# A change to a kernel

A Trainium2 kernel in raw Bass for eight cores. Each change is traced through the code before it is run; then its result is given, and at the end why.

## The inputs

The reference program's inputs, by name, type and shape, before any split over the cores:

~~~text
L0_attn_x: float32 [1, 8192, 2048]
L0_attn_Wq: float32 [2048, 2048]
L0_attn_Wk: float32 [512, 2048]
L0_attn_Wv: float32 [512, 2048]
L0_attn_Wo: float32 [2048, 2048]
L0_ffn_W_router: float32 [2048, 8]
L0_ffn_W_gate: float32 [2048, 5504]
L0_ffn_W_up: float32 [2048, 5504]
L0_ffn_W_down: float32 [5504, 2048]
L0_ffn_sA_gate: float32 [2048, 8]
L0_ffn_sB_gate: float32 [8, 5504]
L0_ffn_sA_up: float32 [2048, 8]
L0_ffn_sB_up: float32 [8, 5504]
L0_ffn_sA_down: float32 [5504, 8]
L0_ffn_sB_down: float32 [8, 2048]
L0_ffn_A_gate: float32 [8, 2048, 8]
L0_ffn_B_gate: float32 [8, 8, 5504]
L0_ffn_A_up: float32 [8, 2048, 8]
L0_ffn_B_up: float32 [8, 8, 5504]
L0_ffn_A_down: float32 [8, 5504, 8]
L0_ffn_B_down: float32 [8, 8, 2048]
L0_ffn_expert_bias: float32 [8]
~~~

## The kernel

This version passes the check below. Parts that the changes do not touch are left out, as marked.

~~~python
import numpy as np
import ml_dtypes
from contextlib import ExitStack
import concourse.bass as bass
import concourse.mybir as mybir
from concourse.bass_utils import run_bass_kernel_spmd
F32 = mybir.dt.float32
F16 = mybir.dt.float16
BF16 = mybir.dt.bfloat16
AF = mybir.ActivationFunctionType
ALU = mybir.AluOpType
AX = mybir.AxisListType
BF = ml_dtypes.bfloat16
D = 2048
NT = 8192
NCORE = 8
TPC = NT // NCORE
NMY = TPC // 128
NH = 16
NKV = 4
HD = 128
DFF = 5504
NDFF = DFF // 128
NCB = D // 128
NBLK = NT // 512
NKJ = NKV * NBLK
QG = [(0, 0), (0, 1), (1, 0), (3, 0), (2, 0)]
NQJ = 4 * len(QG)
NJ = NKJ + NQJ
NU = 2 * NH
GS = [3] * 10 + [2] + [3] * 10 + [2]
G0 = [sum(GS[:g]) for g in range(len(GS))]
NG = len(GS)
NTOT = NU * NG
NP = 6
NCH = 11
AJ = ([(w, 4 * b + t) for w in "kv" for b in range(2) for t in range(4)]
      + [(w, 4 * b + t) for b in range(2, NBLK) for w in "kv" for t in range(4)]
      + [("q", NKJ + q) for q in range(NQJ)])
AN = {job: n for n, job in enumerate(AJ)}
HJ = [(p, t) for p in range(2, 8) for t in range(4)]
HU = list(range(8)) + list(range(9, 25))
HG = {g: 2 if g == 10 else 1 for g in range(3, 18)}
HG0 = {g: 2 if g in (8, 10, 12) else 1 for g in range(5, 18)}
RMS_EPS = float(np.finfo(np.float32).eps)
LN_EPS = 1e-5
SCALE = HD ** -0.5
SHIFT = -5.0
CONST = 8320
KC = 10368
KSQ = KC + 4096
MBE = KSQ + 2048
SVB = MBE + 8192
VTMP = SVB + 2048
QST = VTMP + 2048
VNST = QST + 2048
XS = VNST + 1024
XT = XS + 8192
WK = XT + 6 * 4096
WV = WK + 16384
KTR = WV + 16384
VR = KTR + 65536
VNT = WV + 8192
ACCB = XS
YT3 = ACCB + 3 * 3072
PB = YT3 + 8192
C_SM = XS - 1024
X2A = ACCB
X20 = WK + 16384
C_TOK = X2A + 8192
X2B = PB
XN2B = PB + 8192
SGB = XN2B + 4096
HIDB = KTR
HIDC = VR
XN2T = KTR + 32768
RUP = VR + 32768
VBG = RUP + NCB * 152 * 2
VBU = VR + 49152
VBD = VBU + DFF * 2
WGU = [KC, X2A, KC + 8192]
WDP = [XN2B, XS - 1024 - 4096, YT3, YT3 + 4096, RUP, RUP + 4096, RUP + 8192, RUP + 12288, KC, KC + 8192, X2A]
X2R = [XN2T + NMY * 1536 * 2, X2B, VBU]
GU = [(0, 0), (1, 0), (2, 0), (0, 1), (1, 1), (2, 1)] + [(n, nh) for n in range(3, NDFF) for nh in range(2)]
NGU = len(GU)
class Tally:
    def __init__(self):
        self.n = 0
    def up(self):
        self.n += 1
        return 1
def build():
    nc = bass.Bass("TRN2", target_bir_lowering=False, dynamic_dma_scratch_size=8192)
    xT = nc.dram_tensor("xT", [NBLK, 128, NCB * 512], F32, kind="ExternalInput").ap()
    x_my = nc.dram_tensor("x_my", [TPC, D], F32, kind="ExternalInput").ap()
    wq_g = nc.dram_tensor("wq_g", [4, 128, 4 * D], F32, kind="ExternalInput").ap()
    wk_r = nc.dram_tensor("wk_r", [128, NCB * 512], F32, kind="ExternalInput").ap()
    wv_r = nc.dram_tensor("wv_r", [128, NCB * 512], F32, kind="ExternalInput").ap()
    woT = nc.dram_tensor("woT", [D, D], F32, kind="ExternalInput").ap()
    wg_r = nc.dram_tensor("wg_r", [NDFF, 128, D], F32, kind="ExternalInput").ap()
    wu_r = nc.dram_tensor("wu_r", [NDFF, 128, D], F32, kind="ExternalInput").ap()
    wd_r = nc.dram_tensor("wd_r", [4, 128, NDFF * 512], F32, kind="ExternalInput").ap()
    rup = nc.dram_tensor("rup", [128, NCB * 152], F32, kind="ExternalInput").ap()
    vbg = nc.dram_tensor("vbg", [72, DFF], F32, kind="ExternalInput").ap()
    vbu = nc.dram_tensor("vbu", [72, DFF], F32, kind="ExternalInput").ap()
    udn = nc.dram_tensor("udn", [128, NDFF * 72], F32, kind="ExternalInput").ap()
    vbd = nc.dram_tensor("vbd", [72, D], F32, kind="ExternalInput").ap()
    ebias = nc.dram_tensor("ebias", [128, 8], F32, kind="ExternalInput").ap()
    eye = nc.dram_tensor("eye", [128, 128], BF16, kind="ExternalInput").ap()
    out = nc.dram_tensor("out", [TPC, D], F32, kind="ExternalOutput").ap()
    qtd = nc.dram_tensor("qtd", [TPC, D], BF16, kind="Internal").ap()
    kd = nc.dram_tensor("kd", [NT, 512], BF16, kind="Internal").ap()
    x2d = nc.dram_tensor("x2d", [TPC, D], F32, kind="Internal").ap()
    ctx = ExitStack()
    def at(name, shape, dt, off):
        return nc.alloc_sbuf_tensor_at(name, shape, dt, offset=off)
    def ps(st, name, shape, dt):
        return st.enter_context(nc.psum_tensor(name, shape, dt))
    def sem(name):
        return ctx.enter_context(nc.semaphore(name))
    bump = [CONST]
    def small(name, shape, dt, size):
        t = at(name, shape, dt, bump[0])
        bump[0] += (size + 31) // 32 * 32
        assert bump[0] <= KC
        return t
# ... lines 127 to 143 left out
    ebias_sb = small("ebias_sb", [128, 8], F32, 32)
    kc = [at(f"kc{i}", [128, 512], F32, o) for i, o in enumerate([KC, KC + 2048, MBE])]
    ksq = [at(f"ksq{i}", [128, 512], BF16, KSQ + 1024 * i) for i in range(2)]
    khat = [at(f"khat{i}", [128, 512], BF16, MBE + 2048 + 1024 * i) for i in range(4)]
# ... lines 148 to 154 left out
    xsq = [at(f"xsq{i}", [128, 1024], BF16, KTR + 16384 + 4096 + 2048 * i) for i in range(2)]
    xt = [at(f"xt{i}", [128, 2048], BF16, o) for i, o in enumerate(
        [XT + 8192, XT + 12288, XT + 16384, XT + 20480, XT, XT + 4096, XS, XS + 4096])]
    wk_sb = at("wk_sb", [128, NCB * 512], BF16, WK)
    wv_sb = at("wv_sb", [128, NCB * 512], BF16, WV)
    wq_sb = [at(f"wq{i}", [128, 4 * D], BF16, o) for i, o in enumerate([KTR + 32768, KTR + 49152, WK, KTR + 16384])]
    vnT_sb = at("vnT_sb", [128, NKV * TPC], BF16, VNT)
    KT_sb = at("KT_sb", [128, NKV * NT], BF16, KTR)
# ... lines 163 to 168 left out
    P_sb = [at(f"P{i}", [128, 1536], BF16, PB + 3072 * i if i < 5 else QST) for i in range(NP)]
    yT = [at(f"yT{k}", [128, 4 * TPC], BF16, o) for k, o in enumerate([WK, WK + 8192, VR + 24576, YT3])]
    wo_sb = [at(f"wo{h}", [128, D], BF16, o + 4096 * (h % 4))
             for h, o in zip(range(NH), [KTR] * 4 + [VR] * 4 + [KTR + 16384] * 4 + [VR + 16384] * 2 + [XS - 8192] * 2)]
# ... lines 173 to 181 left out
    nmC = [at(f"nmC{i}", [128, 1], F32, C_SM + 352 + 32 * i) for i in range(2)]
    e8 = at("e8", [128, 8], F32, C_SM + 416)
    sc8 = at("sc8", [128, 8], F32, C_SM + 448)
    bi8 = at("bi8", [128, 8], F32, C_SM + 480)
# ... lines 186 to 199 left out
    hid = ([at(f"hid{n}", [128, TPC], BF16, WK + 2048 * n) for n in range(12)]
           + [at(f"hid{n}", [128, TPC], BF16, HIDB + 2048 * (n - 12)) for n in range(12, 28)]
           + [at(f"hid{n}", [128, TPC], BF16, HIDC + 2048 * (n - 28)) for n in range(28, NDFF)])
    wg_sb = [at(f"wg{i}", [128, D], BF16, o) for i, o in enumerate(WGU)]
    wu_sb = [at(f"wu{i}", [128, D], BF16, o + 4096) for i, o in enumerate(WGU)]
    udn_sb = at("udn_sb", [128, NDFF * 72], BF16, X2B)
    sg = [at(f"sg{i}", [128, 512], BF16, SGB + 1024 * i) for i in range(3)]
    wd_sb = [at(f"wdc{i}", [128, 2048], BF16, o) for i, o in enumerate(WDP)]
    ffn = at("ffn", [128, NMY * 1536], BF16, XN2T)
    x2r = [at(f"x2r{i}", [128, D], F32, o) for i, o in enumerate(X2R)]
    bnE = at("bnE", [128, NMY * 24], F32, C_SM)
    mvE = at("mvE", [128, 2], F32, C_SM + 768)
# ... lines 212 to 228 left out
    pC0 = ExitStack()
    T0f = ps(pC0, "T0f", [128, 512], F32)
    pC0.close()
    T0b = ps(pC, "T0b", [128, 1024], BF16)
# ... lines 233 to 278 left out
    vbd_in, udn_in = sem("vbd_in"), sem("udn_in")
    rt_done, e8_done, tok_done = sem("rt_done"), sem("e8_done"), sem("tok_done")
    wt_done, tw_done = sem("wt_done"), sem("tw_done")
    wg_in, wu_in = [sem(f"wg_in{i}") for i in range(3)], [sem(f"wu_in{i}") for i in range(3)]
# ... lines 283 to 292 left out
    def xt_at(b, cb):
        p = 4 * b + cb // 4
        return xt[p % 8][:, (cb % 4) * 512:(cb % 4 + 1) * 512]
    def v_tile(t):
        return V_sb[:, :].rearrange("p (k t d) -> p k t d", k=NKV, t=NT // 128)[:, :, t, :]
    def four(ap):
        return ap.rearrange("p (k d) -> p k d", k=4)
    def adds(n):
        u, g = divmod(n, NG)
        return u * (NG - 1) + (max(g - 1, 1) if g else 0)
    def two(ap):
        return ap.rearrange("p (k d) -> p k d", k=2)
    def half_block(b, hh):
        return two(xt[(4 * b + hh // 2) % 8][:, (hh % 2) * 1024:(hh % 2 + 1) * 1024])
    def pair(w, j, cb):
        return w[:, j * 4096 + cb * 256:j * 4096 + (cb + 1) * 256]
    def q_group(w, cb):
        return w[:, :].rearrange("p (k c d) -> p k c d", k=2, c=NCB)[:, :, cb, :]
    def x_own(i):
        b = i // 4 if i < NKJ else 14 + QG[(i - NKJ) // 4][1]
        return evb[b % 2][:, i % 4:i % 4 + 1]
    def tokens(t):
        return slice(t * 128, (t + 1) * 128)
    def sync(s):
        s.dma_start(out=eye_sb[:, :], in_=eye).then_inc(c_in, 16)
        s.dma_start(out=ebias_sb[:, :], in_=ebias).then_inc(c_in, 16)
        def store_k(i):
            s.wait_ge(kh_done, i + 1)
            s.dma_start(out=kd[i * 128:(i + 1) * 128, :], in_=khat[i % 4][:, :]).then_inc(k_st[i % 4], 16)
        def turn_k(h, r0, rows):
            s.dma_start_transpose(out=KT_sb[:, h * NT + r0:h * NT + r0 + rows].unsqueeze(1),
                                  in_=kd[r0:r0 + rows, h * 128:(h + 1) * 128]).then_inc(kt_in[h], 16)
        def turn_block(b):
            for j in range(4):
                s.wait_ge(k_st[j], 16 * (b + 1))
            turn_k(0, b * 512, 512)
        def store_group(q):
            grp, part = QG[q // 4]
            i = NKJ + q
            s.wait_ge(kh_done, i + 1)
            s.dma_start(out=qtd[part * 512 + (q % 4) * 128:part * 512 + (q % 4 + 1) * 128, grp * 512:(grp + 1) * 512],
                        in_=khat[i % 4][:, :]).then_inc(k_st[i % 4], 16)
        def load_q(u):
            h, part = divmod(u, 2)
            if (h // 4, part) in QG:
                for j in range(4):
                    s.wait_ge(k_st[j], 16 * (NBLK + QG.index((h // 4, part)) + 1))
            else:
                for i in range(2):
                    s.wait_ge(hq_st[i], 16 * 2 * (h // 2 - 1))
            s.dma_start_transpose(out=qth[u % 4][:, :].unsqueeze(1),
                                  in_=qtd[part * 512:(part + 1) * 512, h * 128:(h + 1) * 128]).then_inc(qth_in[u % 4], 16)
        def store_q(k):
            p, t = HJ[k]
            s.wait_ge(hh_done, k + 1)
            s.dma_start(out=qtd[512 + t * 128:640 + t * 128, p * 256:(p + 1) * 256], in_=qhb[k % 2][:, :]).then_inc(hq_st[k % 2], 16)
        for i in range(NKJ):
            store_k(i)
            if i % 4 == 1 and i >= 4:
                turn_block(i // 4 - 1)
        for q in range(NQJ):
# ... lines 354 to 379 left out
        for t in range(NMY):
            s.wait_ge(x2c_done, 4 * (t + 1))
            s.dma_start(out=x2d[tokens(t), :], in_=x2[t % 2][:, :]).then_inc(x2_st[t % 2], 16)
            if t + 2 < NMY:
                s.dma_start(out=xr[t % 2][:, :], in_=x_my[tokens(t + 2), :]).then_inc(xr_in[t % 2], 16)
        s.wait_ge(u_done, NGU)
        s.wait_ge(t2_done, NGU)
        for i in range(2):
            s.wait_ge(x2_st[i], 16 * (NMY // 2))
# ... lines 389 to 403 left out
    def gpsimd(g):
        g.memset(mhalf[:, :], -0.5)
        def xt_piece(p):
            b, k = divmod(p, 4)
            if p >= 8:
                if k < 3:
                    g.wait_ge(xt_free, 3 * (b - 2) + k + 1)
                else:
                    g.wait_ge(v_done, 4 * (b - 2) + 4)
            g.dma_start(out=xt[p % 8][:, :], in_=xT[b, :, k * 2048:(k + 1) * 2048]).then_inc(xt_in[p % 8], 16)
        def query_weights(grp, c):
            g.dma_start(out=wq_sb[grp][:, c * 2048:(c + 1) * 2048],
                        in_=wq_g[grp, :, c * 2048:(c + 1) * 2048]).then_inc(wq_in[grp], 16)
# ... lines 417 to 423 left out
        for p in range(8, 4 * NBLK):
            xt_piece(p)
            b = p // 4
            if p % 4 == 3 and 6 <= b < 14:
                query_weights((b - 6) // 4, (b - 6) % 4)
        g.wait_ge(sv_done, NBLK)
# ... lines 430 to 435 left out
        def then(ins):
            ins.then_inc(pool_seq, gp.up())
            g.wait_ge(pool_seq, gp.n)
        def hidden_hat(k):
# ... lines 440 to 451 left out
        def hidden_weights(p):
            if p >= 6:
                g.wait_ge(hj_done, 4 * (p - 3))
            for c in range(2):
                o = (p % 2) * 4096 + c * 2048
                g.dma_start(out=wqb[p % 2][:, c * 2048:(c + 1) * 2048], in_=wq_g[p // 2, :, o:o + 2048]).then_inc(hw_in[p % 2], 16)
        def out_weights(h):
            if h < 4 or h >= 14:
                g.wait_ge(hj_done, len(HJ))
            g.dma_start(out=wo_sb[h][:, :], in_=woT[tokens(h), :]).then_inc(wo_in[h // 4], 16)
# ... lines 462 to 480 left out
        for n in range(NDFF):
# ... lines 482 to 487 left out
            else:
                g.wait_ge(u_done, GU.index((n - 3, 1)) + 1)
            g.dma_start(out=wg_sb[n % 3][:, :], in_=wg_r[n]).then_inc(wg_in[n % 3], 16)
            g.dma_start(out=wu_sb[n % 3][:, :], in_=wu_r[n]).then_inc(wu_in[n % 3], 16)
# ... lines 492 to 495 left out
        for n in range(4 * NCH):
# ... lines 497 to 500 left out
            elif n == 4:
                g.wait_ge(u_done, NGU)
            elif n >= NCH:
                g.wait_ge(dch_done, n - NCH + 1)
            g.dma_start(out=wd_sb[n % NCH][:, 0:size], in_=wd_r[j, :, c * 2048:c * 2048 + size]).then_inc(wd_in[n % NCH], 16)
    def vector(v):
        dv = Tally()
        def step(ins):
            ins.then_inc(dve_seq, dv.up())
            v.wait_ge(dve_seq, dv.n)
        def x_add(b, hh):
            p = 4 * b + hh // 2
            v.wait_ge(xt_in[p % 8], 16 * (p // 8 + 1))
            s = two(sx[:, :])
            if hh == 1:
                if b >= 1:
                    v.wait_ge(sv_done, b)
                v.tensor_tensor(s, half_block(b, 0), half_block(b, 1), ALU.add).then_inc(sx_done, 1)
            else:
                v.wait_ge(sx_done, 8 * b + hh - 1)
                v.tensor_tensor(s, s, half_block(b, hh), ALU.add).then_inc(sx_done, 1)
        def q_add(b, hh):
            s = two(sq[:, :])
            v.wait_ge(xq_done, 8 * b + hh + 1)
            if hh == 1:
                v.tensor_tensor(s, two(xsq[0][:, :]), two(xsq[1][:, :]), ALU.add).then_inc(sq_sum, 1)
            else:
                v.wait_ge(sq_sum, 8 * b + hh - 1)
                v.tensor_tensor(s, s, two(xsq[hh % 2][:, :]), ALU.add).then_inc(sq_sum, 1)
        def fold(b):
            s = two(sx[:, :])
            v.wait_ge(sx_done, 8 * b + 7)
            v.tensor_tensor(s[:, 0, :], s[:, 0, :], s[:, 1, :], ALU.add).then_inc(sx_done, 1)
            s = two(sq[:, :])
            v.wait_ge(sq_sum, 8 * b + 7)
            v.tensor_tensor(s[:, 0, :], s[:, 0, :], s[:, 1, :], ALU.add).then_inc(sq_sum, 1)
        def stats(b):
            v.wait_ge(sv_done, b + 1)
            m = mv[b % 2]
            step(v.tensor_scalar(m[:, :], ssp[1][:, 0:8], 1.0 / D, None, ALU.mult))
            step(v.tensor_tensor(msq[:, :], m[:, 0:4], m[:, 0:4], ALU.mult))
            step(v.tensor_tensor(m[:, 4:8], m[:, 4:8], msq[:, :], ALU.subtract))
            v.tensor_scalar(evb[b % 2][:, :], m[:, 4:8], LN_EPS, RMS_EPS, ALU.add, ALU.mult).then_inc(var_done, 1)
        def neg_mean(b):
            v.wait_ge(rs_done, b + 1)
            v.scalar_tensor_tensor(nmr[b % 2][:, :], mv[b % 2][:, 0:4], -1.0, rr[b % 2][:, :],
                                   ALU.mult, ALU.mult).then_inc(nm_done, 1)
        def centre(i):
            b, c = divmod(i, 4)
            v.wait_ge(kq_done, i + 1)
            if i == 0:
                v.wait_ge(skn_done, 1)
            if c == 0:
                v.wait_ge(var_done, b + 1)
            if i >= 3:
                v.wait_ge(kh_done, i - 2)
            v.scalar_tensor_tensor(kc[i % 3][:, :], skn[:, :], mv[b % 2][:, c:c + 1], accp[AN["k", i] % 5][:, :],
                                   ALU.mult, ALU.add).then_inc(kc_done, 1)
        def reduce(i):
            v.wait_ge(sq_done, i + 1)
            if i >= 2:
                v.wait_ge(rk_done, i - 1)
            v.tensor_reduce(kss[i % 2][:, :], four(ksq[i % 2][:, :]), AX.X, ALU.add).then_inc(red_done, 1)
        def hat(i):
            v.wait_ge(rk_done, i + 1)
            if i >= 4:
                v.wait_ge(k_st[i % 4], 16 * (i // 4))
            src = kc[i % 3] if i < NKJ or i >= NJ - 3 else accp[AN["q", i] % 5]
            v.tensor_tensor(four(khat[i % 4][:, :]), four(src[:, :]), krk[i % 2][:, :].unsqueeze(2).to_broadcast([128, 4, 128]),
                            ALU.mult).then_inc(kh_done, 1)
        def own_centre(s, k):
            t = xt[(56 + 4 * s + k) % 8]
            if k == 0:
                v.wait_ge(mbh_done, s + 1)
                v.wait_ge(v_done, 4 * (15 + s))
            v.tensor_tensor(four(t[:, :]), four(t[:, :]), mbh[:, :].unsqueeze(1).to_broadcast([128, 4, 512]),
                            ALU.subtract).then_inc(xc_done, 1)
        def values_out(b, t):
            v.wait_ge(v_done, 4 * b + t + 1)
            v.wait_ge(vt_done, 4 * b + t + 1)
            v.scalar_tensor_tensor(v_tile(4 * b + t), four(accp[AN["v", 4 * b + t] % 5][:, :]), rr[b % 2][:, t:t + 1],
                                   four(vtmp[t % 2][:, :]), ALU.mult, ALU.add).then_inc(ve_done, 1)
        v.memset(onesb[:, :], 1.0)
        v.memset(onesh[:, :], 1.0).then_inc(ones_done, 1)
        def adds_of(b, h0, h1):
            for hh in range(h0, h1):
                x_add(b, hh)
                q_add(b, hh)
# ... lines 589 to 680 left out
        for q in range(NQJ):
# ... lines 682 to 685 left out
            if q >= 1:
                hat(i - 1)
            if q % 2 == 0 and 1 <= q // 2 <= NMY:
                t = q // 2 - 1
                v.wait_ge(vrs_done, t + 1)
                if t >= 1:
                    v.wait_ge(vtr_done, t)
                v.tensor_tensor(four(vnst[:, :]), v_tile(56 + t), vr4[:, :].unsqueeze(2).to_broadcast([128, 4, 128]),
                                ALU.mult).then_inc(vn_done, 1)
            if q % 2 == 1 and q // 2 < NMY:
                v.wait_ge(vsq_done, q // 2 + 1)
                step(v.tensor_reduce(vs4[:, :], four(vsq[:, :]), AX.X, ALU.add))
                v.tensor_scalar(vs4[:, :], vs4[:, :], 1e-24, None, ALU.max).then_inc(vred_done, 1)
            reduce(i)
            if q % 2 == 1 and 1 <= q // 2 <= NMY:
                t = q // 2 - 1
                v.wait_ge(vtr_done, t + 1)
# ... lines 703 to 718 left out
        def join(u, part):
            a = accs[u % 2]
            v.wait_ge(add_done, adds((u + 1) * NG))
            if part == 1:
                v.wait_ge(join_done, 2 * u + 1)
            v.tensor_tensor(a[:, 0:512], a[:, 0:512], a[:, (1 + part) * 512:(2 + part) * 512], ALU.add).then_inc(join_done, 1)
        def take_y(u):
            v.wait_ge(pv_done, (u + 1) * NG)
            v.tensor_copy(ysb[u % 2][:, :], yps[u % 2][:, :]).then_inc(ysb_done, 1)
        def vn_of(u):
            return vnT_sb[:, (u // 8) * TPC + (u % 2) * 512:(u // 8) * TPC + (u % 2 + 1) * 512]
        def product(u):
            v.wait_ge(ysb_done, u + 1)
            v.tensor_tensor(prod[:, :], ysb[u % 2][:, :], vn_of(u), ALU.mult).then_inc(prod_done, 1)
        def correct(u):
            v.wait_ge(dot_done, u + 1)
            if u == 0:
                for j in range(2):
                    v.wait_ge(k_st[j], 16 * (NJ // 4))
            v.tensor_tensor(corr[:, :], yps[u % 2][:, :], vn_of(u), ALU.mult).then_inc(corr_done, 1)
        def subtract(u):
            v.wait_ge(corr_done, u + 1)
            v.tensor_tensor(ysb[u % 2][:, :], ysb[u % 2][:, :], corr[:, :], ALU.subtract).then_inc(sub_done, 1)
        def take_sums(u):
            v.wait_ge(rsum_done, u + 1)
            v.tensor_copy(rsm[:, :], yps[u % 2][:, :]).then_inc(rsm_done, 1)
        def invert(u, part):
            r = rsm[:, part * 256:(part + 1) * 256]
            v.wait_ge(rsm_done, u + 1)
            v.reciprocal(r, r).then_inc(rec_done, 1)
        def divide(u):
            h, qb = divmod(u, 2)
            v.wait_ge(rec_done, 2 * u + 2)
            v.wait_ge(sub_done, u + 1)
            v.tensor_tensor(yT[h // 4][:, (h % 4) * TPC + qb * 512:(h % 4) * TPC + (qb + 1) * 512],
                            ysb[u % 2][:, :], rsm[:, :], ALU.mult).then_inc(yT_done, 1)
        def hidden_out(k):
            u = HU[k]
            v.wait_ge(hj_done, k + 1)
            if k >= 1:
                v.wait_ge(hh_done, k)
            v.tensor_copy(qraw[:, :], yps[(u + 1) % 2][:, 0:256]).then_inc(hr_done, 1)
        def hidden_reduce(k):
            v.wait_ge(hs_done, k + 1)
            v.tensor_reduce(hss[:, :], two(qsq[:, :]), AX.X, ALU.add).then_inc(hss_done, 1)
        for n in range(NTOT):
            u, g = divmod(n, NG)
            accumulate(n)
            if u >= 1:
# ... lines 768 to 775 left out
                if g == 20:
                    take_sums(u - 1)
            if g == 16 and u in HU:
                hidden_out(HU.index(u))
            if g == 19 and u in HU:
                hidden_reduce(HU.index(u))
            if u >= 2:
# ... lines 783 to 803 left out
        divide(NU - 1)
        def moments_wo(t):
            for c in range(4):
                v.wait_ge(wo_done, 2 * t + c // 2 + 1)
                ins = v.bn_stats(bnC[0][:, c * 6:(c + 1) * 6], wop[(2 * t + c // 2) % 3][:, (c % 2) * 512:(c % 2 + 1) * 512])
            step(ins)
            v.bn_aggr(mvC[0][:, :], bnC[0][:, :]).then_inc(cv_done, 1)
            v.wait_ge(cr_done, 2 * t + 1)
            v.scalar_tensor_tensor(nmC[0][:, :], mvC[0][:, 0:1], -1.0, rC[0][:, :], ALU.mult, ALU.mult).then_inc(cn_done, 1)
        def residual(t):
            v.wait_ge(xr_in[t % 2], 16 * (t // 2 + 1))
            for c in range(4):
                part = slice(c * 512, (c + 1) * 512)
                v.wait_ge(ce_done, 4 * t + c + 1)
                v.tensor_tensor(x2[t % 2][:, part], x2[t % 2][:, part], xr[t % 2][:, part], ALU.add).then_inc(x2c_done, 1)
            for c in range(4):
                v.wait_ge(x2c_done, 4 * t + c + 1)
                ins = v.bn_stats(bnC[1][:, c * 6:(c + 1) * 6], x2[t % 2][:, c * 512:(c + 1) * 512])
            step(ins)
            v.bn_aggr(mvC[1][:, :], bnC[1][:, :]).then_inc(cv_done, 1)
            v.wait_ge(cr_done, 2 * t + 2)
            v.scalar_tensor_tensor(nmC[1][:, :], mvC[1][:, 0:1], -1.0, rC[1][:, :], ALU.mult, ALU.mult).then_inc(cn_done, 1)
        def route(t):
            v.wait_ge(e8_done, t + 1)
            step(v.tensor_scalar(e8[:, :], e8[:, :], 1.0, None, ALU.add))
            step(v.reciprocal(sc8[:, :], e8[:, :]))
            step(v.tensor_tensor(bi8[:, :], sc8[:, :], ebias_sb[:, :], ALU.add))
            step(v.tensor_reduce(rst[:, 0:1], bi8[:, :], AX.X, ALU.max))
            step(v.tensor_scalar(mk8[:, :], bi8[:, :], rst[:, 0:1], None, ALU.is_equal))
            step(v.scalar_tensor_tensor(mk8[:, :], mk8[:, :], -1e30, bi8[:, :], ALU.mult, ALU.add))
            step(v.tensor_reduce(rst[:, 1:2], mk8[:, :], AX.X, ALU.max))
            step(v.tensor_scalar(mk8[:, :], bi8[:, :], rst[:, 1:2], None, ALU.is_ge))
            step(v.tensor_tensor(mk8[:, :], mk8[:, :], sc8[:, :], ALU.mult))
            step(v.tensor_reduce(rst[:, 2:3], mk8[:, :], AX.X, ALU.add))
            step(v.tensor_scalar(rst[:, 2:3], rst[:, 2:3], 1e-8, 8.0, ALU.add, ALU.mult))
            step(v.reciprocal(rst[:, 3:4], rst[:, 2:3]))
            step(v.tensor_scalar(w72f[:, 8:72].rearrange("p (e r) -> p e r", e=8),
                                 mk8[:, :].unsqueeze(2).to_broadcast([128, 8, 8]), rst[:, 3:4], None, ALU.mult))
            if t >= 1:
                v.wait_ge(wt_done, t)
            v.tensor_tensor(tok[:, 0:144].rearrange("p (c r) -> p c r", c=2),
                            T0f[:, 8:152].rearrange("p (c r) -> p c r", c=2),
                            w72f[:, :].unsqueeze(1).to_broadcast([128, 2, 72]), ALU.mult)
            v.tensor_copy(tok[:, 144:216], w72f[:, :]).then_inc(tok_done, 1)
        def place_factors(t):
            v.wait_ge(wt_done, t + 1)
            v.tensor_copy(tgu[:, :].rearrange("p (c q) -> p c q", c=3)[:, :, tokens(t)],
                          T1b[0:72, 0:384].rearrange("p (c q) -> p c q", c=3)).then_inc(tw_done, 1)
        step(v.memset(w72f[:, 0:8], 0.125))
        for s in range(NMY + 2):
            if 1 <= s <= NMY:
                moments_wo(s - 1)
                residual(s - 1)
            if s >= 2:
                route(s - 2)
                place_factors(s - 2)
        for i, (n, nh) in enumerate(GU):
            v.wait_ge(u_done, i + 1)
            v.wait_ge(silu_done, i + 1)
            if n == 8 and nh == 0:
                v.wait_ge(x2_st[0], 16 * (NMY // 2))
            v.tensor_tensor(hid[n][:, nh * 512:(nh + 1) * 512], sg[i % 3][:, :], gup[(i + 1) % 3][:, 512:1024],
                            ALU.mult).then_inc(hid_done, 1)
        for nh in range(2):
            v.wait_ge(t2_done, NGU - 1 + nh)
            part = slice(nh * 512, (nh + 1) * 512)
            v.tensor_tensor(t2s[:, part], t2p[0:72, part], tgu[:, 2 * TPC + nh * 512:2 * TPC + (nh + 1) * 512],
                            ALU.mult).then_inc(t2s_done, 1)
        for j in range(3):
            for q in range(NMY):
                v.wait_ge(q_done, j * NMY + q + 1)
                v.bn_stats(bnE[:, q * 24 + j * 6:q * 24 + (j + 1) * 6], ops[q][:, :]).then_inc(eb_done, 1)
        for t in range(NMY):
            v.wait_ge(q_done, 3 * NMY + t + 1)
            v.bn_stats(bnE[:, t * 24 + 18:t * 24 + 24], ops[t][:, :]).then_inc(eb_done, 1)
            v.wait_ge(eb_done, 3 * NMY + t + 1)
            v.bn_aggr(mvE[:, :], bnE[:, t * 24:(t + 1) * 24]).then_inc(eva_done, 1)
            v.wait_ge(er_done, t + 1)
            v.scalar_tensor_tensor(nmE[:, :], mvE[:, 0:1], -1.0, rE[:, :], ALU.mult, ALU.mult).then_inc(en_done, 1)
            x = x2r[t % 3]
            if t == NMY - 1:
                for c in range(4):
                    part = slice(c * 512, (c + 1) * 512)
                    v.wait_ge(xm_done, t + 1 + c)
                    v.tensor_tensor(x[:, part], x[:, part], x2r[2][:, part], ALU.add).then_inc(out_done, 1)
# ... lines 889 to 893 left out
    def scalar(a):
        ac = Tally()
        def rsqrt(dst, tmp, src, eps):
            a.activation(tmp, src, AF.Ln, bias=eps).then_inc(act_seq, ac.up())
            a.wait_ge(act_seq, ac.n)
            return a.activation(dst, tmp, AF.Exp, scale=-0.5)
        def x_square(b, hh):
            p = 4 * b + hh // 2
            a.wait_ge(xt_in[p % 8], 16 * (p // 8 + 1))
            if hh >= 2:
                a.wait_ge(sq_sum, 8 * b + max(hh - 2, 1))
            elif b >= 1:
                a.wait_ge(sq_sum, 8 * b)
            a.activation(two(xsq[hh % 2][:, :]), half_block(b, hh), AF.Square).then_inc(xq_done, 1)
        def x_rstd(b):
            a.wait_ge(var_done, b + 1)
            rsqrt(rr[b % 2][:, :], lnv[:, :], mv[b % 2][:, 4:8], LN_EPS).then_inc(rs_done, 1)
        def own_mean(s):
            a.wait_ge(sm_done, s + 1)
            if s == 1:
                a.wait_ge(xc_done, 4)
            a.activation(mbh[:, :], misc[:, :], AF.Copy, scale=1.0 / D).then_inc(mbh_done, 1)
        def square(i):
            if i < NKJ:
# ... lines 918 to 930 left out
        def k_rstd(i):
            a.wait_ge(red_done, i + 1)
            if i >= 2:
                a.wait_ge(kh_done, i - 1)
            a.activation(krk[i % 2][:, :], kss[i % 2][:, :], AF.Ln, bias=x_own(i), scale=1.0 / HD).then_inc(act_seq, ac.up())
            a.wait_ge(act_seq, ac.n)
            a.activation(krk[i % 2][:, :], krk[i % 2][:, :], AF.Exp, scale=-0.5).then_inc(rk_done, 1)
        def v_mean(b, t):
            n = 4 * b + t
            if t == 0:
                a.wait_ge(nm_done, b + 1)
            if n >= 2:
                a.wait_ge(ve_done, n - 1)
            a.activation(vtmp[t % 2][:, :], svb[:, :], AF.Copy, scale=nmr[b % 2][:, t:t + 1]).then_inc(vt_done, 1)
        for hh in range(8):
            x_square(0, hh)
        a.wait_ge(sk_done, 1)
        a.activation(skn[:, :], ssp[0][:, :], AF.Copy, scale=-1.0).then_inc(skn_done, 1)
        x_rstd(0)
        square(0)
# ... lines 951 to 1016 left out
        for q in range(NQJ):
# ... lines 1018 to 1020 left out
            t = q // 2
            if t < NMY and q % 2 == 0:
                if t == 0:
                    a.wait_ge(ve_done, 4 * NBLK)
                else:
                    a.wait_ge(vred_done, t)
                a.activation(four(vsq[:, :]), v_tile(56 + t), AF.Square).then_inc(vsq_done, 1)
            if t < NMY and q % 2 == 1:
                a.wait_ge(vred_done, t + 1)
                if t >= 1:
                    a.wait_ge(vn_done, t)
                rsqrt(vr4[:, :], lnv[:, :], vs4[:, :], 0.0).then_inc(vrs_done, 1)
        for n in range(NTOT):
            w = GS[n % NG] * 512
            a.wait_ge(s_done, n + 1)
            if n >= NP:
                a.wait_ge(pv_done, n - NP + 1)
                a.wait_ge(add_done, adds(n - NP + 1))
            a.activation(P_sb[n % NP][:, 0:w], S_ps[(n + 1) % 2][:, 0:w], AF.Exp, scale=SCALE, bias=SHIFT).then_inc(e_done, 1)
            if n == 1:
                k_rstd(NJ - 1)
        def chain(t):
            a.wait_ge(cv_done, 2 * t + 1)
            rsqrt(rC[0][:, :], lnC[:, :], mvC[0][:, 1:2], LN_EPS).then_inc(cr_done, 1)
            a.wait_ge(cn_done, 2 * t + 1)
            if t >= 2:
                a.wait_ge(x2_st[t % 2], 16 * (t // 2))
            for c in range(4):
                a.activation(x2[t % 2][:, c * 512:(c + 1) * 512],
                             wop[(2 * t + c // 2) % 3][:, (c % 2) * 512:(c % 2 + 1) * 512],
                             AF.Identity, scale=rC[0][:, :], bias=nmC[0][:, :]).then_inc(ce_done, 1)
        def normal(t):
            a.wait_ge(cv_done, 2 * t + 2)
            rsqrt(rC[1][:, :], lnC[:, :], mvC[1][:, 1:2], LN_EPS).then_inc(cr_done, 1)
            a.wait_ge(cn_done, 2 * t + 2)
            if t >= 2:
                a.wait_ge(tr_done, 2 * (t - 1))
            a.activation(xn2[t % 2][:, :], x2[t % 2][:, :], AF.Identity, scale=rC[1][:, :],
                         bias=nmC[1][:, :]).then_inc(xn2_done, 1)
        def place_xT(t):
            for r, T in enumerate((T0b, T1b)):
                a.wait_ge(tr_done, 2 * t + r + 1)
                a.activation(xn2T[:, :].rearrange("p (c q) -> p c q", c=NCB)[:, r * 8:(r + 1) * 8, tokens(t)],
                             T[:, :].rearrange("p (c q) -> p c q", c=8), AF.Copy).then_inc(xnT_done, 1)
        for s in range(NMY + 2):
            if s >= 2:
                place_xT(s - 2)
            if 1 <= s <= NMY:
                chain(s - 1)
            if s >= 2:
                a.wait_ge(rt_done, s - 1)
                if s >= 3:
                    a.wait_ge(tok_done, s - 2)
                a.activation(e8[:, :], T0f[:, 0:8], AF.Exp, scale=-1.0).then_inc(e8_done, 1)
            if 1 <= s <= NMY:
                normal(s - 1)
        for i in range(NGU):
            a.wait_ge(g_done, i + 1)
            if i >= 3:
                a.wait_ge(hid_done, i - 2)
            a.activation(sg[i % 3][:, :], gup[(i + 1) % 3][:, 0:512], AF.Silu).then_inc(silu_done, 1)
        for j in range(3):
            for q in range(NMY):
                a.wait_ge(eb_done, j * NMY + q + 1)
                a.activation(ffn[:, q * 1536 + j * 512:q * 1536 + (j + 1) * 512], ops[q][:, :], AF.Copy).then_inc(ev_done, 1)
        for t in range(NMY):
            a.wait_ge(eva_done, t + 1)
            if t >= 1:
                a.wait_ge(out_done, t)
            rsqrt(rE[:, :], lnE[:, :], mvE[:, 1:2], LN_EPS).then_inc(er_done, 1)
            a.wait_ge(en_done, t + 1)
            a.wait_ge(x2r_in[t % 3], 16 * (t // 3 + 1))
            if t == NMY - 1:
                a.wait_ge(out_st[2], 32)
                for c in range(4):
                    src = ffn[:, t * 1536 + c * 512:t * 1536 + (c + 1) * 512] if c < 3 else ops[t][:, :]
                    a.activation(x2r[2][:, c * 512:(c + 1) * 512], src, AF.Identity, scale=rE[:, :],
                                 bias=nmE[:, :]).then_inc(xm_done, 1)
                break
            a.activation(x2r[t % 3][:, :], x2r[t % 3][:, :], AF.Identity, bias=nmE[:, :]).then_inc(xm_done, 1)
    def tensor(te):
        def acc_free(n):
            if n < 5:
                return
            what, i = AJ[n - 5]
            if what == "k":
                te.wait_ge(kc_done, i + 1)
            elif what == "v":
                te.wait_ge(ve_done, i + 1)
            else:
                te.wait_ge(kh_done, i + 1)
        def xt_wait(b, k):
            p = 4 * b + k
            te.wait_ge(xt_in[p % 8], 16 * (p // 8 + 1))
        def key_product(b, t, cb):
            n = AN["k", 4 * b + t]
            mm = te.matmul(accp[n % 5][:, :], xt_at(b, cb)[:, tokens(t)], wk_sb[:, cb * 512:(cb + 1) * 512],
                           start=(cb == 0), stop=(cb == NCB - 1))
            if cb == NCB - 1:
                mm.then_inc(kq_done, 1)
# ... lines 1121 to 1135 left out
        def value_block(b):
            for cb in range(NCB):
                if b == 0 and cb % 4 == 0:
                    te.wait_ge(wv_in[cb // 4], 16)
                for t in range(4):
# ... lines 1141 to 1145 left out
                    if cb == NCB - 1:
                        mm.then_inc(v_done, 1)
                if cb % 4 == 3 and cb < NCB - 1:
                    mm.then_inc(xt_free, 1)
                if b == 0:
# ... lines 1151 to 1176 left out
        for b in range(2, NBLK):
            for t in range(4):
                acc_free(AN["k", 4 * b + t])
                for cb in range(NCB):
                    if t == 0 and cb % 4 == 0:
                        xt_wait(b, cb // 4)
                    key_product(b, t, cb)
                    if t == 0 and cb == 11:
                        x_sums(b)
            value_block(b)
        for q in range(NQJ):
# ... lines 1188 to 1197 left out
            for cb in range(NCB):
                mm = te.matmul(accp[n % 5][:, :], xt_at(14 + part, cb)[:, tokens(q % 4)], q_group(wq_sb[grp], cb),
                               start=(cb == 0), stop=(cb == NCB - 1))
                if cb == 3 and q % 2 == 0 and 2 <= q // 2 < NMY + 2:
                    t = q // 2 - 2
                    te.wait_ge(vn_done, t + 1)
# ... lines 1204 to 1211 left out
        def scores(n):
# ... lines 1213 to 1220 left out
            else:
                te.wait_ge(e_done, n - 1)
            if g == 0 and u % 8 == 0:
                te.wait_ge(kt_in[kvh], 16 * (4 if kvh else NBLK))
            if g == 0:
# ... lines 1226 to 1232 left out
        def values(n):
            u, g = divmod(n, NG)
            kvh = u // 8
            te.wait_ge(e_done, n + 1)
            if g == 0 and u == 1:
                te.wait_ge(hr_done, 1)
            if g == 0 and u >= 2:
                te.wait_ge(rsm_done, u - 1)
            for j in range(GS[g]):
# ... lines 1242 to 1245 left out
        def dots(u):
            te.wait_ge(prod_done, u + 1)
            if u + 1 in HU:
                te.wait_ge(hr_done, HU.index(u + 1) + 1)
            te.matmul(yps[u % 2][:, :], onesb[:, :], prod[:, :], start=True, stop=True).then_inc(dot_done, 1)
        def row_sums(u):
            te.wait_ge(corr_done, u + 1)
            te.wait_ge(join_done, 2 * u + 2)
            te.matmul(yps[u % 2][:, :], onesh[:, :], accs[u % 2][:, 0:512], start=True, stop=True).then_inc(rsum_done, 1)
        def hidden_part(u, c0, c1):
            k = HU.index(u)
            p, t = HJ[k]
            if c0 == 0:
                if u >= 1:
                    te.wait_ge(ysb_done, u)
                if t == 0 and p >= 4:
                    te.wait_ge(hw_in[p % 2], 32 * (p // 2 - 1))
            for cb in range(c0, c1):
# ... lines 1264 to 1268 left out
        for n in range(NTOT + 2):
# ... lines 1270 to 1277 left out
            parts = HG if u >= 1 else HG0
            if u in HU and g in parts:
                c = sum(parts[i] for i in parts if i < g)
                hidden_part(u, c, c + parts[g])
            if n >= 2:
                values(n - 2)
        def wo_part(t, half, h0, h1):
            if h0 == 0:
                n = 2 * t + half
                if n >= 3:
                    te.wait_ge(ce_done, 2 * (n - 2))
            for h in range(h0, h1):
                if t == 0 and half == 0:
                    if h % 4 == 0:
                        te.wait_ge(wo_in[h // 4], 64)
                    if h == NH - 1:
                        te.wait_ge(yT_done, NU - 1)
                for c in range(2):
                    mm = te.matmul(wop[(2 * t + half) % 3][:, c * 512:(c + 1) * 512],
                                   yT[h // 4][:, (h % 4) * TPC + t * 128:(h % 4) * TPC + (t + 1) * 128],
                                   wo_sb[h][:, half * 1024 + c * 512:half * 1024 + (c + 1) * 512],
                                   start=(h == 0), stop=(h == NH - 1))
            if h1 == NH:
                mm.then_inc(wo_done, 1)
        def turn(t):
            te.wait_ge(xn2_done, t + 1)
            for r, T in enumerate((T0b, T1b)):
                if t >= 1:
                    te.wait_ge(tok_done if r == 0 else tw_done, t)
                for j in range(8):
                    c = r * 8 + j
                    mm = te.transpose(T[:, j * 128:(j + 1) * 128], xn2[t % 2][:, c * 128:(c + 1) * 128], eye_sb[:, :])
                mm.then_inc(tr_done, 1)
        def router(t):
            te.wait_ge(xnT_done, 2 * t + 2)
            if t == 0:
                te.wait_ge(rup_in, 16)
            for cb in range(NCB):
                mm = te.matmul(T0f[:, 0:152], xn2T[:, cb * TPC + t * 128:cb * TPC + (t + 1) * 128],
                               rup_sb[:, cb * 152:(cb + 1) * 152], start=(cb == 0), stop=(cb == NCB - 1))
            mm.then_inc(rt_done, 1)
        def turn_factors(t):
            te.wait_ge(tok_done, t + 1)
            for k in range(3):
                mm = te.transpose(T1b[0:72, k * 128:(k + 1) * 128], tok[:, k * 72:(k + 1) * 72], eye_sb[:, :])
            mm.then_inc(wt_done, 1)
        te.wait_ge(yT_done, NU - 2)
        te.wait_ge(c_in, 32)
        for s in range(NMY):
            if s == NMY // 2:
                te.wait_ge(yT_done, NU)
            wo_part(s, 0, 0, 8)
            if s >= 2:
                router(s - 2)
            wo_part(s, 0, 8, NH)
            if s == 0:
                dots(NU - 1)
            wo_part(s, 1, 0, 8)
            if s == 0:
                row_sums(NU - 1)
            wo_part(s, 1, 8, NH)
            if s >= 2:
                turn_factors(s - 2)
            if s >= 1:
                turn(s - 1)
        def gate(i):
            n, nh = GU[i]
            te.wait_ge(wg_in[n % 3], 16 * (n // 3 + 1))
            if i == 0:
                te.wait_ge(xnT_done, NMY)
                te.wait_ge(ce_done, 28)
            elif i < 3:
                te.wait_ge(ce_done, 28 + 2 * i)
            else:
                te.wait_ge(hid_done, i - 2)
            if i == 3:
                te.wait_ge(xnT_done, 2 * NMY)
            for cb in range(NCB):
                te.matmul(gup[(i + 1) % 3][:, 0:512], wg_sb[n % 3][:, cb * 128:(cb + 1) * 128],
                          xn2T[:, cb * TPC + nh * 512:cb * TPC + (nh + 1) * 512], start=(cb == 0), stop=False)
            if i == 0:
                te.wait_ge(vbg_in, 16)
                te.wait_ge(tw_done, NMY // 2)
            if i == 3:
                te.wait_ge(tw_done, NMY)
            te.matmul(gup[(i + 1) % 3][:, 0:512], vbg_sb[:, n * 128:(n + 1) * 128], tgu[:, nh * 512:(nh + 1) * 512],
                      start=False, stop=True).then_inc(g_done, 1)
        def up(i):
            n, nh = GU[i]
            te.wait_ge(wu_in[n % 3], 16 * (n // 3 + 1))
            for cb in range(NCB):
                te.matmul(gup[(i + 1) % 3][:, 512:1024], wu_sb[n % 3][:, cb * 128:(cb + 1) * 128],
                          xn2T[:, cb * TPC + nh * 512:cb * TPC + (nh + 1) * 512], start=(cb == 0), stop=False)
            if i == 0:
                te.wait_ge(vbu_in, 16)
            te.matmul(gup[(i + 1) % 3][:, 512:1024], vbu_sb[:, n * 128:(n + 1) * 128],
                      tgu[:, TPC + nh * 512:TPC + (nh + 1) * 512], start=False, stop=True).then_inc(u_done, 1)
        def low_rank(i):
            n, nh = GU[i]
            te.wait_ge(hid_done, i + 1)
            if i == 0:
                te.wait_ge(udn_in, 16)
            te.matmul(t2p[0:72, nh * 512:(nh + 1) * 512], udn_sb[:, n * 72:(n + 1) * 72],
                      hid[n][:, nh * 512:(nh + 1) * 512], start=(n == 0), stop=(n == NDFF - 1)).then_inc(t2_done, 1)
        for i in range(NGU):
            if i == 2:
                router(NMY - 1)
            gate(i)
            if i == 0:
                router(NMY - 2)
            if i == 1:
                turn_factors(NMY - 2)
                turn(NMY - 1)
            if i >= 5:
                low_rank(i - 1)
            up(i)
            if i == 2:
                turn_factors(NMY - 1)
            if i == 4:
                for k in range(4):
                    low_rank(k)
        def down(j, q, f0, f1):
            for f in range(f0, f1):
                c = f // 4
                mm = te.matmul(ops[q][:, :], hid[f][:, tokens(q)], wd_sb[c][:, (f % 4) * 512:(f % 4 + 1) * 512],
                               start=(f == 0), stop=False)
            return mm
        def close(j, q):
            if j == 0 and q == 0:
                te.wait_ge(t2s_done, 2)
                te.wait_ge(vbd_in, 16)
            te.matmul(ops[q][:, :], t2s[:, tokens(q)], vbd_sb[:, j * 512:(j + 1) * 512],
                      start=False, stop=True).then_inc(q_done, 1)
        for j in range(3):
            for c in range(NCH):
                te.wait_ge(wd_in[c], 16 * (j + 1))
                f0, f1 = 4 * c, min(4 * c + 4, NDFF)
                if c == 0 or c == NCH - 1:
                    for q in range(NMY):
                        if c == 0 and j == 0:
                            if q in (0, 2):
                                te.wait_ge(hid_done, NGU - 2 + q // 2)
                            if q == 4:
                                low_rank(NGU - 1)
                            if q >= 6:
                                te.wait_ge(t2s_done, q - 5)
# ... lines 1424 to 1490 left out
def kernel(**inputs):
    in_maps = prep_inputs(inputs)
    nc = build()
    res = run_bass_kernel_spmd(nc, in_maps, core_ids=list(range(NCORE)))
    out = np.concatenate([np.asarray(r["out"]) for r in res.results], axis=0)
    return out.reshape(1, NT, D).astype(np.float32)
~~~

## The check

Each version is built for the chip and then run in the instruction-level simulator with its race detector on. The run must end, and the outputs must be finite and agree with the reference within bounds. A version can fail by a data race, a semaphore race, a deadlock, NaN or inf, wrong values, a read of memory that it has not written, or a refusal by the build. The simulator fills memory that was never written with NaN and refuses most reads of bytes that still belong to an earlier tile.

## Change 1, to the kernel above

~~~diff
--- before.py
+++ after.py
@@ -850,13 +850,15 @@
             v.tensor_copy(tgu[:, :].rearrange("p (c q) -> p c q", c=3)[:, :, tokens(t)],
                           T1b[0:72, 0:384].rearrange("p (c q) -> p c q", c=3)).then_inc(tw_done, 1)
         step(v.memset(w72f[:, 0:8], 0.125))
-        for s in range(NMY + 2):
+        for s in range(NMY + 3):
             if 1 <= s <= NMY:
                 moments_wo(s - 1)
+            if s >= 3:
+                place_factors(s - 3)
+            if 1 <= s <= NMY:
                 residual(s - 1)
-            if s >= 2:
+            if 2 <= s < NMY + 2:
                 route(s - 2)
-                place_factors(s - 2)
         for i, (n, nh) in enumerate(GU):
             v.wait_ge(u_done, i + 1)
             v.wait_ge(silu_done, i + 1)
@@ -1063,17 +1065,17 @@
                 a.activation(xn2T[:, :].rearrange("p (c q) -> p c q", c=NCB)[:, r * 8:(r + 1) * 8, tokens(t)],
                              T[:, :].rearrange("p (c q) -> p c q", c=8), AF.Copy).then_inc(xnT_done, 1)
         for s in range(NMY + 2):
+            if 1 <= s <= NMY:
+                chain(s - 1)
             if s >= 2:
                 place_xT(s - 2)
             if 1 <= s <= NMY:
-                chain(s - 1)
+                normal(s - 1)
             if s >= 2:
                 a.wait_ge(rt_done, s - 1)
                 if s >= 3:
                     a.wait_ge(tok_done, s - 2)
                 a.activation(e8[:, :], T0f[:, 0:8], AF.Exp, scale=-1.0).then_inc(e8_done, 1)
-            if 1 <= s <= NMY:
-                normal(s - 1)
         for i in range(NGU):
             a.wait_ge(g_done, i + 1)
             if i >= 3:
@@ -1327,19 +1329,19 @@
             if s == NMY // 2:
                 te.wait_ge(yT_done, NU)
             wo_part(s, 0, 0, 8)
+            if s >= 3:
+                turn_factors(s - 3)
             if s >= 2:
-                router(s - 2)
+                turn(s - 2)
             wo_part(s, 0, 8, NH)
             if s == 0:
                 dots(NU - 1)
             wo_part(s, 1, 0, 8)
             if s == 0:
                 row_sums(NU - 1)
+            if s >= 2:
+                router(s - 2)
             wo_part(s, 1, 8, NH)
-            if s >= 2:
-                turn_factors(s - 2)
-            if s >= 1:
-                turn(s - 1)
         def gate(i):
             n, nh = GU[i]
             te.wait_ge(wg_in[n % 3], 16 * (n // 3 + 1))
@@ -1353,6 +1355,8 @@
             if i == 3:
                 te.wait_ge(xnT_done, 2 * NMY)
             for cb in range(NCB):
+                if i == 3 and cb == 11:
+                    turn_factors(NMY - 1)
                 te.matmul(gup[(i + 1) % 3][:, 0:512], wg_sb[n % 3][:, cb * 128:(cb + 1) * 128],
                           xn2T[:, cb * TPC + nh * 512:cb * TPC + (nh + 1) * 512], start=(cb == 0), stop=False)
             if i == 0:
@@ -1380,19 +1384,20 @@
             te.matmul(t2p[0:72, nh * 512:(nh + 1) * 512], udn_sb[:, n * 72:(n + 1) * 72],
                       hid[n][:, nh * 512:(nh + 1) * 512], start=(n == 0), stop=(n == NDFF - 1)).then_inc(t2_done, 1)
         for i in range(NGU):
+            gate(i)
+            if i == 0:
+                turn_factors(NMY - 3)
+                turn(NMY - 2)
             if i == 2:
                 router(NMY - 1)
-            gate(i)
+            if i >= 5:
+                low_rank(i - 1)
+            up(i)
             if i == 0:
                 router(NMY - 2)
             if i == 1:
                 turn_factors(NMY - 2)
                 turn(NMY - 1)
-            if i >= 5:
-                low_rank(i - 1)
-            up(i)
-            if i == 2:
-                turn_factors(NMY - 1)
             if i == 4:
                 for k in range(4):
                     low_rank(k)
~~~

### Trace

1. The diff, hunk by hunk.
 - Vector loop: `range(NMY + 2)` becomes `range(NMY + 3)`. `place_factors` moves from `s - 2` (after `route`) to `s - 3` (between `moments_wo` and `residual`). It touches T1b, `tgu`, `wt_done`, `tw_done`.
 - Scalar loop: the order becomes `chain(s-1)`, `place_xT(s-2)`, `normal(s-1)`, e8. It touches `wop`, T0b/T1b, `x2`, `xn2`, T0f.
 - Tensor `s` loop: `turn_factors(s-3)` and `turn(s-2)` go inside the first half of `wo_part(s, 0)`; `router(s-2)` goes inside `wo_part(s, 1)`. It touches T0f, T0b, T1b, `tok`.
 - `gate`: `turn_factors(NMY - 1)` moves inside the `cb` loop at `i == 3 and cb == 11`.
 - Tensor `GU` loop: `turn_factors(5)`, `turn(6)`, `router(6)`, `turn_factors(6)`, `turn(7)`, `router(7)` are placed anew, and the old `turn_factors(7)` after `up(2)` is removed.

2. Relative order of the T0/T1 users on the tensor queue. Before: turn(0), router(0), turn_factors(0), turn(1), and so on. After, with s=2: turn(0), router(0); s=3: turn_factors(0), turn(1), router(1); s=7: turn_factors(4), turn(5), router(5); then in the `GU` loop turn_factors(5), turn(6), router(6), turn_factors(6), turn(7), router(7), turn_factors(7). The sequence is the same; only its place among the `wo_part` and gate matmuls moved.

3. Could T0f and T0b, which reuse one allocation, now collide? `router(t)` waits `xnT_done` 2t+2, so both reads by `place_xT(t)` are done. `turn(t)` waits `tok_done` t before T0b, and `route(t-1)` reads T0f before that increment; the e8 read precedes it through `e8_done`. For T1b, `turn(t)` waits `tw_done` t, and `turn_factors(t)` follows `router(t)` on the same queue, hence follows the `place_xT(t)` reads. Those semaphores cover every pair.

4. Steady state, s=3. Tensor: wo(3,0) first half needs `ce_done` 8, which chain(1) gives in scalar trip 2. `turn_factors(0)` needs `tok_done` 1: route(0) in vector trip 2, whose e8 needs router(0) in tensor trip 2. `turn(1)` needs `tw_done` 1: place_factors(0) in vector trip 3 after moments_wo(2), which needs `wo_done` 6 (end of tensor trip 2) and `cr_done` 5 from scalar chain(2). Scalar reaches chain(2) after e8(0), which router(0) has released. wo(3,1) needs `ce_done` 10: two activations of chain(2). `router(1)` needs `xnT_done` 4: place_xT(1) after chain(2), with `tr_done` 4 from turn(1). No cycle here.

5. Buffer reuse. `normal(t)` waits `tr_done` 2(t-1), so turn(t-2) has read `xn2[t%2]`; for t=2 that is 2, turn(0), issued in tensor trip 2 and so available in scalar trip 3. `tok` is single: route(t) waits `wt_done` t, met by turn_factors(t-1) in tensor trip t+2, the same trip number as route(t). The single `e8` waits `tok_done` s-2. All hold.

6. Tail, s=8 and the first gates. gate(0) needs `ce_done` 28 (chains 0..6), `xnT_done` 8 and `tw_done` 4: place_factors(3) runs in vector trip 6. Then turn_factors(5) needs `tok_done` 6 (route(5), vector trip 7), and turn(6) needs `tw_done` 6: place_factors(5) in vector trip 8 after moments_wo(7), where `wo_done` is 16. up(0), then router(6) with `xnT_done` 14 from place_xT(6) in scalar trip 8. gate(1) needs `ce_done` 30 and up(1) follows; turn_factors(6) needs `tok_done` 7 (route(6), vector trip 8, after e8(6)); turn(7) needs `tw_done` 7, from place_factors(6) in vector trip 9. gate(2) needs `ce_done` 32. router(7) needs `xnT_done` 16 from scalar trip 9. up(2) follows. Everything to here is reachable.

7. The last factor transpose, t=7. Vector trip 9 ends with route(7): `e8_done` 8 follows router(7), and `wt_done` 7 follows turn_factors(6). `tok_done` reaches 8. Vector trip 10 then runs only `place_factors(s - 3)`, that is place_factors(7): `v.wait_ge(wt_done, t + 1)` with value 8. `wt_done` gains 1 per `turn_factors` call, so the eighth must come from turn_factors(7).

8. Does the tensor queue reach that call? It now sits in gate(3), inside `for cb in range(NCB)`. Ahead of the loop gate runs `else: te.wait_ge(hid_done, i - 2)`; with i=3 this is `hid_done` ≥ 1. The only printed increment of `hid_done` is in vector's `for i, (n, nh) in enumerate(GU)` loop, which comes after the whole `s` loop and hence after place_factors(7). Could it be met another way? Lines 889 to 893, left out of vector, come later still on that queue.

9. The cycle, then: the tensor engine holds at gate(3) for `hid_done` 1; vector holds at place_factors(7) for `wt_done` 8; turn_factors(7) sits behind the tensor engine's wait. The tensor queue may only pull weight loads ahead, while matmuls keep program order, as the Trainium skill states; a transpose is itself a matmul, and each engine runs its own instruction stream. Nothing can slip past. In the old order turn_factors(7) followed up(2), ahead of gate(3), so vector left its loop first. `u_done` and `silu_done` for i=0 are long satisfied; they do not help, since vector has not got there.

10. Other places, briefly. Transposes amid the open gate(3) group write T1b, not `gup`, so that group's accumulation bits are not at stake. gup[1] for gate(0) replaces wop n=13, covered by `ce_done` 28. Waits in the unseen parts of gpsimd and sync cannot raise `wt_done` or `hid_done` on any printed line.

11. Weighing: the orders in steps 2 to 6 are covered by semaphores, and no race shows on the printed lines. The circular wait of step 9 depends on no timing and occurs on every schedule: tensor and vector should stop for ever around gate(3). The forecast is a deadlock.

Verdict before the run: it deadlocks (chance of passing: 2 in 100).

### Result

The version deadlocked.

~~~text
DeadlockException: Deadlock detected!
simulate(): machine quiescent with 5 timeline(s) still parked — deadlock:
  Core 0: PE waits for DVE, DVE waits for PE.
  Core 0: PE is stuck at I-21727 (EventSemaphore, just before kernel.py:1360): hid_done (Sem223) is 0 and must be >= 1. DVE I-6666 (TensorTensor, kernel.py:867) would add 1, but comes 4 instructions after I-6662, where DVE is stuck; 85 more instructions would add to it.
  Core 0: DVE is stuck at I-6662 (EventSemaphore, just before kernel.py:850): wt_done (Sem212) is 7 and must be >= 8. PE I-21743 (Matmult, kernel.py:1324) would add 1, but comes 16 instructions after I-21727, where PE is stuck.
  Core 0: PL is stuck at I-1243 (EventSemaphore, just before kernel.py:490): u_done (Sem221) is 3 and must be >= 4. PE I-21768 (Matmult, kernel.py:1377) would add 1, but comes 41 instructions after I-21727, where PE is stuck; 82 more instructions would add to it.
  Core 0: ACT is stuck at I-11381 (EventSemaphore, just before kernel.py:1083): g_done (Sem220) is 3 and must be >= 4. PE I-21750 (Matmult, kernel.py:1367) would add 1, but comes 23 instructions after I-21727, where PE is stuck; 82 more instructions would add to it.
  Core 0: SP is stuck at I-757 (EventSemaphore, just after kernel.py:382): u_done (Sem221) is 3 and must be >= 86. PE I-21768 (Matmult, kernel.py:1377) would add 1, but comes 41 instructions after I-21727, where PE is stuck; 82 more instructions would add to it.
~~~

## Trying a fix

Step 9 of the trace found this cycle: PE at line 1360 needs `hid_done` 1, and DVE at line 850 needs `wt_done` 8 from behind that wait. Moving `place_factors(NMY - 1)` after the third hidden product breaks it and keeps the transpose inside `gate(3)`.

~~~diff
--- before.py
+++ after.py
@@ -851,5 +851,5 @@
                           T1b[0:72, 0:384].rearrange("p (c q) -> p c q", c=3)).then_inc(tw_done, 1)
         step(v.memset(w72f[:, 0:8], 0.125))
-        for s in range(NMY + 3):
+        for s in range(NMY + 2):
             if 1 <= s <= NMY:
                 moments_wo(s - 1)
@@ -867,4 +867,6 @@
             v.tensor_tensor(hid[n][:, nh * 512:(nh + 1) * 512], sg[i % 3][:, :], gup[(i + 1) % 3][:, 512:1024],
                             ALU.mult).then_inc(hid_done, 1)
+            if i == 2:
+                place_factors(NMY - 1)
         for nh in range(2):
             v.wait_ge(t2_done, NGU - 1 + nh)
~~~

Products 0 to 2 need only `u_done` and `silu_done` 3, both reachable before `gate(3)`. They release its `hid_done` wait, then `turn_factors(7)` and `place_factors(7)` follow, giving `tw_done` 8 before its factor matmul. Those products write inside the former `yT[0]`, whose reads are over. The remaining risk is a buffer conflict in left-out lines that the deadlock hid. Chance of passing: 88 in 100.

The patched version passed the check.

The patched version passed the check, so the run confirms that the cycle is gone and that no second fault showed; it was not run on a chip. The patch cures the fault and leaves every tensor hunk of the change in place. It gives up only `place_factors(7)` ahead of the first three products; by the printed waits, after the first product alone would also do, which was not run. Its remark on left-out lines was a guess. No printed line needs the same mend.

## Why change 1 failed

The rule comes from the code and the message: a wait that can be met only by an instruction behind a second wait on another queue closes a cycle when that second wait can be met only by an instruction behind the first. Before the change, `turn_factors(7)` stood after `up(2)`, ahead of `gate(3)`.

A chip would hang too: the queues keep matmul order, and the Trainium skill lists unsatisfiable waits as a cause of hangs. That was not run.

The trace in hindsight. Steps 7 to 9 decided it, and the message names the same two waits.

Step 1 is false in placing `turn_factors(s-3)` and `turn(s-2)` "inside the first half of `wo_part(s, 0)`": they follow `wo_part(s, 0, 0, 8)` and precede `wo_part(s, 0, 8, NH)`, so they stand between the halves.

Recounted, the values of steps 4 to 6 hold: `ce_done` 8, 10, 28, 30, 32; `tw_done` 4, 6, 7; `xnT_done` 14, 16. The counts `u_done` 3 and `g_done` 3 confirm that everything up to `up(2)` was reachable.

Step 10 rests on left-out lines where it has `gup` share memory with `wop` and T1b stand apart from `gup`. The patched version keeps the transposes within `gate(3)`, and no race was reported.

To carry over. When an instruction is moved past a wait on its queue, list which engine's later increments that wait needs, and check that the engine does not itself wait, directly or through other engines, for the moved instruction first. Do this above all at the last trip, where a software pipeline meets the next loop.
